# A change to a kernel

A Trainium2 kernel in Tile for eight cores. Each change is traced through the code before it is run; then its result is given, and at the end why.

## The inputs

From the reference program:

~~~python
kernel_name = 'mk_sandwich_d1_jaxref_r4_a4320f'
~~~

The reference program's inputs, by name, type and shape, before any split over the cores:

~~~text
L0_attn_x: bfloat16 [4, 1024, 256]
L0_attn_c_attn_w: bfloat16 [768, 256]
L0_attn_c_attn_b: bfloat16 [768]
L0_attn_q2l_w: bfloat16 [32, 16]
L0_attn_q2l_b: bfloat16 [32]
L0_attn_kv2l_w: bfloat16 [32, 16]
L0_attn_kv2l_b: bfloat16 [32]
L0_attn_l2o_w: bfloat16 [16, 32]
L0_attn_l2o_b: bfloat16 [16]
L0_attn_wqk_w: bfloat16 [32, 32]
L0_attn_wqk_b: bfloat16 [32]
L0_attn_cproj_w: bfloat16 [256, 256]
L0_attn_cproj_b: bfloat16 [256]
L0_ffn_w_qkv: bfloat16 [256, 768]
L0_ffn_w_o: bfloat16 [256, 256]
L0_ffn_g1: bfloat16 [256]
L0_ffn_b1: bfloat16 [256]
L0_ffn_wg: bfloat16 [256, 8]
L0_ffn_w1: bfloat16 [8, 256, 1024]
L0_ffn_bb1: bfloat16 [8, 1024]
L0_ffn_w2: bfloat16 [8, 1024, 256]
L0_ffn_bb2: bfloat16 [8, 256]
L0_ffn_g2: bfloat16 [256]
L0_ffn_b2: bfloat16 [256]
~~~

## The kernel

This version passes the check below. Parts that the changes do not touch are left out, as marked.

~~~python
import contextlib
import ml_dtypes
import numpy as np
import concourse.bass as bass
from concourse import mybir
from concourse.kernels.custom_comms.operand import DstId, remote_transfer
from concourse.libnrt import PhysicalAddress, get_dma_mask_from_physical, logical_to_physical_core_id
BF = mybir.dt.bfloat16
F32 = mybir.dt.float32
ACT = mybir.ActivationFunctionType
ALU = mybir.AluOpType
I32 = mybir.dt.int32
AX = mybir.AxisListType
P = 128
NEG = -1.0e30
LIMIT = (60.0 * 4.0) ** 2
def input_shard_spec():
    return {"L0_attn_x": (("core_a", "core_b"), None, None)}
def _consts():
    bf = ml_dtypes.bfloat16
    cols, names, off = [], {}, 0
    def add(name, a):
        nonlocal off
        full = np.zeros((P, a.shape[1]), np.float32)
        full[: a.shape[0]] = a
        names[name] = (off, a.shape[0], a.shape[1])
        off += a.shape[1]
        cols.append(full)
    i = np.arange(P)
    add("ident", np.eye(P))
    add("i32rep", np.tile(np.eye(32), (1, 8)))
# ... lines 32 to 57 left out
    add("i16rep", np.tile(np.eye(16), (1, 8)))
# ... lines 59 to 61 left out
    L, T = 32, 1024
# ... lines 63 to 73 left out
    c4, s4 = np.tile(cos, (4, 1)), np.tile(sin, (4, 1))
    cf = np.concatenate([rotT, kb, c4[:, :512], s4[:, :512], c4[:, 512:], s4[:, 512:]], 1).astype(np.float32)
    return cb, names, ncrit, cf
def _phys(logical, node):
    return logical_to_physical_core_id(logical, node, trn_type="TRN2")
def kernel(tc, ins, outs):
# ... lines 80 to 85 left out
    hh = pid % 2
    V, S, G, PE = nc.vector, nc.scalar, nc.gpsimd, nc.tensor
    mm = PE.matmul
    with contextlib.ExitStack() as st:
        cp = st.enter_context(tc.tile_pool(name="cp", bufs=1))
        wp = st.enter_context(tc.tile_pool(name="wp", bufs=2))
        ptp = st.enter_context(tc.tile_pool(name="ptp", bufs=2))
        ps_s = st.enter_context(tc.tile_pool(name="ps_s", bufs=5, space=bass.MemoryType.PSUM))
        ps_m = st.enter_context(tc.tile_pool(name="ps_m", bufs=2, space=bass.MemoryType.PSUM))
        ps_o = st.enter_context(tc.tile_pool(name="ps_o", bufs=1, space=bass.MemoryType.PSUM))
        def psm(shape, dt=F32, name="m"):
            return ps_m.tile(shape, dt, tag="m", name=name)
        def pss(shape, dt=F32, name="s"):
            return ps_s.tile(shape, dt, tag="s", name=name)
        psr = pss
        def load(shape, src, dt=BF, eng=None, name=None):
            t = cp.tile(shape, dt, name=name)
            (eng or nc.sync).dma_start(out=t[:], in_=src)
            return t
        col = lambda n: ins["L0_attn_" + n].rearrange("(n o) -> n o", o=1)
        xr = ins["L0_attn_x"][0].rearrange("(t p) c -> p t c", p=P)
        cb = cp.tile([P, cb_np.shape[1]], BF, name="cb")
        nc.sync.dma_start(out=cb[:, 0:ncrit], in_=cb_d[:, 0:ncrit])
        q2l = load([32, 16], ins["L0_attn_q2l_w"][:, :], name="q2l", eng=nc.scalar)
        kv2l = load([32, 16], ins["L0_attn_kv2l_w"][:, :], name="kv2l", eng=nc.scalar)
        x_sb = cp.tile([P, 8, 256], BF, name="x_sb")
        nc.sync.dma_start(out=x_sb[:, 0:4, :], in_=xr[:, 0:4, :])
        wqk = load([32, 32], ins["L0_attn_wqk_w"][:, :], name="wqk", eng=nc.scalar)
        C = {k: cb[0:r, o : o + n] for k, (o, r, n) in cnames.items()}
        caw = ins["L0_attn_c_attn_w"].rearrange("(j n) c -> n j c", j=3)
        wn = cp.tile([P, 3, 256], BF, name="wn")
        nc.scalar.dma_start(out=wn[:], in_=caw[bass.ds(hh * 128, 128), :, :])
        cf = cp.tile([P, cf_np.shape[1]], F32, tag="late", name="cf")
        nc.sync.dma_start(out=cf[:, 0:129], in_=cf_d[:, 0:129])
        nc.sync.dma_start(out=cf[:, 129:1153], in_=cf_d[:, 129:1153])
        bqkv = cp.tile([P, 3], BF, name="bqkv")
        cab = ins["L0_attn_c_attn_b"].rearrange("(j n) -> n j", j=3)
        nc.scalar.dma_start(out=bqkv[:], in_=cab[bass.ds(hh * 128, 128), :])
        lb = cp.tile([32, 4], BF, name="lb")
        for j, n in enumerate(("q2l_b", "kv2l_b", "wqk_b")):
            nc.scalar.dma_start(out=lb[:, j : j + 1], in_=col(n))
        l2o = load([16, 32], ins["L0_attn_l2o_w"][:, :], name="l2o", eng=nc.scalar)
        nc.scalar.dma_start(out=lb[0:16, 3:4], in_=col("l2o_b"))
        nc.sync.dma_start(out=x_sb[:, 4:8, :], in_=xr[:, 4:8, :])
        nc.sync.dma_start(out=cb[:, ncrit:], in_=cb_d[:, ncrit:])
        nc.sync.dma_start(out=cf[:, 1153:2177], in_=cf_d[:, 1153:2177])
        tabs = [(cf[:, 129:641], cf[:, 641:1153]), (cf[:, 1153:1665], cf[:, 1665:2177])]
        rotT, kb1 = cf[:, 0:128], cf[:, 128:129]
        cpw = cp.tile([P, 2, 2, 128], BF, name="cpw")
        cproj = ins["L0_attn_cproj_w"].rearrange("(o p) c -> p o c", p=P)
        nc.sync.dma_start(out=cpw[:, :, 0, :], in_=cproj[:, :, bass.ds(hh * 128, 128)])
        nc.sync.dma_start(out=cpw[:, :, 1, :], in_=cproj[:, :, bass.ds((1 - hh) * 128, 128)])
        row = lambda n: ins["L0_" + n].rearrange("(o n) -> o n", o=1).to_broadcast([P, 256])
        vecs = cp.tile([P, 4, 256], BF, name="vecs")
        cpb = load([1, 256], ins["L0_attn_cproj_b"].rearrange("(o n) -> o n", o=1), name="cpb")
        wqkv = ins["L0_ffn_w_qkv"].rearrange("(k p) (j n) -> p k j n", p=P, j=3)
        w2n = cp.tile([P, 2, 3, 128], BF, name="w2n")
        for k in range(2):
            nc.sync.dma_start(out=w2n[:, k], in_=wqkv[:, k, :, bass.ds(hh * 128, 128)])
        wo = cp.tile([P, 2, 256], BF, name="wo")
        nc.sync.dma_start(out=wo[:, 0, :], in_=ins["L0_ffn_w_o"][bass.ds(hh * 128, 128), :])
        nc.sync.dma_start(out=wo[:, 1, :], in_=ins["L0_ffn_w_o"][bass.ds((1 - hh) * 128, 128), :])
        for j, n in enumerate(("g1", "b1", "g2", "b2")):
            nc.sync.dma_start(out=vecs[:, j, :], in_=row("ffn_" + n))
        wg = load([P, 2, 8], ins["L0_ffn_wg"].rearrange("(k p) e -> p k e", p=P), name="wg")
        bb1n = load([64, 128], ins["L0_ffn_bb1"].rearrange("e (f p) -> (e f) p", p=P), name="bb1n")
        bb2 = load([8, 256], ins["L0_ffn_bb2"][:, :], name="bb2")
        w1 = cp.tile([P, 8, 2, 1024], BF, name="w1")
        w2 = cp.tile([P, 8, 8, 256], BF, name="w2")
        for e in range(8):
            nc.sync.dma_start(out=w1[:, e], in_=ins["L0_ffn_w1"][e].rearrange("(k p) f -> p k f", p=P))
            nc.sync.dma_start(out=w2[:, e], in_=ins["L0_ffn_w2"][e].rearrange("(k p) n -> p k n", p=P))
        nhalf = cp.tile([P, 8], F32, name="nhalf")
        G.memset(nhalf[:], -0.5)
        wqkT2 = cp.tile([32, 2, 64], BF, name="wqkT2")
        G.memset(wqkT2[:], 0.0)
        yo1 = [cp.tile([P, 512], BF, name=f"yo1_{c}") for c in range(2)]
        yo2 = [cp.tile([P, 256], BF, name=f"yo2_{c}") for c in range(2)]
        gath = nc.dram_tensor("gath", [2, 4, 512, 256], BF)
# ... lines 165 to 172 left out
        def arms(fn):
            for arm in tc.SwitchCoreId([mybir.EngineType.Pool], n=256):
                fn(arm, arm.logical % 8)
        def send(arm, rank_to, sem, src, dst):
            tgt = _phys(arm.logical - arm.logical % 8 + rank_to, arm.node_id_4)
            mask = get_dma_mask_from_physical(arm.pa.phys, tgt)
            pa = PhysicalAddress.from_phys(tgt)
            tcc.remote_dma_fused(
                [
                    remote_transfer(
                        dst_ids=[DstId(rid=pa.rid, pnc=pa.pnc)],
                        dma_engine_mask=mask,
                        remote_sem=sem.sem,
                        src=src,
                        dst=dst,
                    )
                ]
            )
            return bin(mask).count("1")
        def ln_stats(src_list, pool=False):
            n = len(src_list)
            mv = wp.tile([P, 4, 2], F32, tag="mv", bufs=4, name="mv")
            rs = wp.tile([P, 4], F32, tag="rs", bufs=4, name="rs")
            for i, s in enumerate(src_list):
                bs = wp.tile([P, 6], F32, tag="bs", bufs=4, name="bs")
                V.bn_stats(out=bs[:], in_=s)
                V.bn_aggr(out=mv[:, i, :], in_=bs[:])
            if pool:
                G.tensor_scalar(out=rs[:, 0:n], in0=mv[:, 0:n, 1], scalar1=1e-5, scalar2=None, op0=ALU.add)
                G.tensor_tensor(out=rs[:, 0:n], in0=rs[:, 0:n], in1=nhalf[:, 0:n], op=ALU.pow)
                return mv, rs
            v = wp.tile([P, 4], F32, tag="nv", name="nv")
            u = wp.tile([P, 4], I32, tag="nu", name="nu")
            w = wp.tile([P, 4], F32, tag="nw", name="nw")
            V.tensor_scalar(out=v[:, 0:n], in0=mv[:, 0:n, 1], scalar1=1e-5, scalar2=None, op0=ALU.add)
            V.tensor_scalar(out=u[:, 0:n], in0=v[:, 0:n].bitcast(I32), scalar1=1, scalar2=None, op0=ALU.logical_shift_right)
            V.tensor_scalar(out=w[:, 0:n], in0=mv[:, 0:n, 1], scalar1=1e-5, scalar2=-0.5, op0=ALU.add, op1=ALU.mult)
            V.tensor_scalar(out=rs[:, 0:n].bitcast(I32), in0=u[:, 0:n], scalar1=-1, scalar2=0x5F3759DF, op0=ALU.mult, op1=ALU.add)
            r, v, w = rs[:, 0:n], v[:, 0:n], w[:, 0:n]
            for _ in range(2):
                V.tensor_tensor(out=v, in0=r, in1=r, op=ALU.mult)
                V.tensor_tensor(out=v, in0=v, in1=w, op=ALU.mult)
                V.scalar_tensor_tensor(out=r, in0=v, scalar=1.5, in1=r, op0=ALU.add, op1=ALU.mult)
            return mv, rs
        def norm(dst, src, mv, rs, i, eng=None):
            (eng or V).tensor_scalar(out=dst, in0=src, scalar1=mv[:, i, 0:1], scalar2=rs[:, i : i + 1], op0=ALU.subtract, op1=ALU.mult)
        def trans4(dst, srcs, ps=None):
            t = (ps or psr)([P, 512], BF)
            for i, s in enumerate(srcs):
                PE.transpose(t[:, i * 128 : i * 128 + 128], s, C["ident"])
            V.tensor_copy(out=dst, in_=t[:, 0 : 128 * len(srcs)])
        def transpose_to(dst, src, r, n):
            t = psr([P, P], BF)
            PE.transpose(t[0:n, 0:r], src, C["ident"][0:r, 0:r])
            V.tensor_copy(out=dst, in_=t[0:n, 0:r])
        def rep(src, r, n, k):
            t = cp.tile([r, k, n], BF, name=nc.make_name("rep", add_next_id=True))
            V.tensor_copy(out=t[:], in_=src.unsqueeze(1).to_broadcast([r, k, n]))
            return t
        def blk(lhs, rhs, mask, n, name):
            t = psr([P, 256])
            mm(t[:, 0:n], lhs, rhs, start=True, stop=True)
            o = cp.tile([P, n], BF, name=name)
            V.tensor_tensor(out=o[:], in0=t[:, 0:n], in1=mask, op=ALU.mult)
            return o
        wall = cp.tile([P, 4, 2, 256], BF, tag="wall", name="wall")
        def comb(j, b, n, name):
            o = wall[:, 2 * j] if n == 256 else cp.tile([P, 2, n], BF, name=name)
# ... lines 241 to 251 left out
        f2 = lambda t: t[:].rearrange("p a b -> p (a b)")
# ... lines 253 to 256 left out
        wqkT = cp.tile([32, 32], BF, name="wqkT")
        transpose_to(wqkT[:], wqk[:], 32, 32)
        V.tensor_copy(out=wqkT2[:, :, 0:32], in_=wqkT[:].unsqueeze(1).to_broadcast([32, 2, 32]))
        wqT, wqTr = comb(0, bq, 256, "wqT")
        wkT, wkTr = comb(1, bk, 256, "wkT")
        ba = cp.tile([P, 4], F32, name="ba")
        bb = cp.tile([P, 4], F32, name="bb")
# ... lines 264 to 269 left out
        V.tensor_copy(out=ba[:], in_=t[:, 0:4])
        t = psr([P, 8])
        mm(t[:, 0:4], rotT, ba[:], start=True, stop=True)
        V.tensor_copy(out=bb[:], in_=t[:, 0:4])
        wsp = [blk(C["i32rep"][:, 0:128], f2(wqkT2), C[f"wm{p}"], 128, f"wsp{p}") for p in range(2)]
        qb = cp.tile([P, 1], F32, name="qb")
        t = psr([P, 8])
        mm(t[:, 0:1], C["islot"], lb[:, 2:3], start=True, stop=True)
        V.tensor_copy(out=qb[:], in_=t[:, 0:1])
        q1 = [cp.tile([P, 8, 512], BF, tag=f"q{c}", name=f"q1_{c}") for c in range(2)]
# ... lines 280 to 282 left out
        ka1 = cp.tile([P, 4, 1024], BF, name="ka1")
        va1 = cp.tile([P, 8, 8, 17], BF, name="va1")
        q2 = {}
        k2 = {}
        va2 = cp.tile([P, 8, 8, 17], BF, name="va2")
        xnTs = []
        def norm1(c):
            xn = wp.tile([P, 4, 256], BF, tag="xn", name="xn")
            for i2 in (0, 2):
                mv, rs = ln_stats([x_sb[:, 4 * c + i2 + i, :] for i in range(2)])
                for i in range(2):
                    norm(xn[:, i2 + i, :], x_sb[:, 4 * c + i2 + i, :], mv, rs, i)
            xnT = wp.tile([P, 2, 512], BF, tag="xT", name="xnT")
            for k in range(2):
                trans4(xnT[:, k, :], [xn[:, i, k * 128 : k * 128 + 128] for i in range(4)])
            xnTs.append(xnT)
        def qk1(c, m):
            cs = slice(c * 512, c * 512 + 512)
            xnT = xnTs[c]
            for qk, (wa, wb) in enumerate(((wqT, wqTr), (wkT, wkTr))):
                ts = []
                for w, tab, bias in ((wa, tabs[c][0], ba), (wb, tabs[c][1], bb)):
                    t = pss([P, 512], name="pj")
                    for k in range(2):
                        mm(t[:], w[:, k, m * 128 : m * 128 + 128], xnT[:, k, :], start=(k == 0), stop=(k == 1))
                    tt = wp.tile([P, 512], BF, tag="rt", bufs=3, name="rt")
                    j = 2 * qk + m
                    V.scalar_tensor_tensor(out=tt[:], in0=t[:], scalar=bias[:, j : j + 1], in1=tab, op0=ALU.add, op1=ALU.mult)
                    ts.append(tt)
                for p in range(2):
                    w = wsp[p][:] if qk == 0 else C[f"ks{p}"]
                    t = pss([P, 512], name="pj2")
                    mm(t[:], w, ts[0][:], start=True, stop=False)
                    mm(t[:], w, ts[1][:], start=False, stop=True)
                    if qk:
                        S.activation(out=ka1[:, 2 * m + p, cs], in_=t[:], func=ACT.Identity, bias=kb1)
                    else:
                        for e in range(2):
                            r = slice(64 * e, 64 * e + 64)
                            S.activation(out=q1[c][r, 4 * m + 2 * p + e, :], in_=t[r, :], func=ACT.Identity, bias=qb[r, :])
        def v1(c):
            t = psr([P, 4, 128], name="v1")
            for i in range(4):
                for k in range(2):
                    mm(t[:, i, :], xnTs[c][:, k, i * 128 : i * 128 + 128], wvT[:, k, :], start=(k == 0), stop=(k == 1))
            V.tensor_tensor(
                out=va1[:, 4 * c : 4 * c + 4, :, 0:16],
                in0=t[:].rearrange("p i (h d) -> p i h d", d=16),
                in1=bvb[:].rearrange("p (h d) -> p h d", d=16).unsqueeze(1).to_broadcast([P, 4, 8, 16]),
                op=ALU.add,
            )
        class Attn:
            def __init__(self, q, k, va, scale, shift, ids, mks):
                self.q, self.k, self.va, self.scale = q, k, va, scale
                self.shift, self.ids, self.mks = shift, ids, mks
                self.yr = {}
            def maxima(self, c, hg):
                ng = c + 1
                kk = P // len(self.ids)
                for h2 in range(0, 4, 2):
                    mx = wp.tile([P, 4, 2, 2], F32, tag="mx", name="mx")
                    for i in range(4):
                        for g in range(ng):
                            n = min(512, (4 * c + i + 1) * 128 - 512 * g)
                            tl = []
                            for e in range(2):
                                h = 4 * hg + h2 + e
                                k, b = self.k(h, 0)
                                t = pss([P, 512], name="sr")
                                tl.append((b, t))
                                mm(t[:, 0:n], self.q(c, h, 0)[:, i * 128 : i * 128 + 128], k[:, g * 512 : g * 512 + n], start=True, stop=True, skip_group_check=True)
                            if g == c:
                                for w, mk in zip(self.ids, self.mks):
                                    for b, t in tl:
                                        mm(t[:, n - 128 : n], w[b : b + kk, :], mk[b : b + kk, :], start=False, stop=True, skip_group_check=True)
                            for e, (b, t) in enumerate(tl):
                                V.tensor_reduce(out=mx[:, i, e, g : g + 1], in_=t[:, 0:n], axis=AX.X, op=ALU.max)
                            yield
                    nm = wp.tile([P, 4, 2], BF, tag="nm", name="nm")
                    V.tensor_reduce(out=nm[:], in_=mx[:, :, :, 0:ng], axis=AX.X, op=ALU.max, negate=True)
                    t = pss([2, 512], BF, name="nmT")
                    for i in range(4):
                        PE.transpose(t[:, i * 128 : i * 128 + 128], nm[:, i, :], C["ident"])
                    mr = wp.tile([2, 512], BF, tag="mr", name="mr")
                    V.tensor_copy(out=mr[:], in_=t[:])
                    for e in range(2):
                        nc.sync.dma_start(out=self.shift(c, 4 * hg + h2 + e), in_=mr[e : e + 1, :])
            def probs(self, c, hg):
                va = self.va
                if hg == 0:
                    self.yr[c] = wp.tile([P, 4, 128], BF, tag="yr", name="yr")
                yr = self.yr[c]
                nf = 4 * c
                W = nf * 512 + 1280
                doff = [nf * 512 + o for o in (0, 512, 896, 1152)]
                po = ps_o.tile([P, 4, 4, 17], F32, tag="o", name="po")
                for h2 in range(0, 4, 2):
                    pt = ptp.tile([P, 2, 4 * 512 + 1280], BF, tag="pt", name="pt")
                    off = 0
                    groups = [[(kb, 0)] for kb in range(nf)] + [[(nf, 0)], [(nf + 1, 128)], [(nf + 2, 256), (nf + 3, 384)]]
                    for grp in groups:
                        ts = [pss([P, 512], name="st") for _ in range(2)]
                        w = 0
                        for kb, q0 in grp:
                            n = 512 - q0
                            for e, t in enumerate(ts):
                                h = 4 * hg + h2 + e
                                mm(
                                    t[:, w : w + n],
                                    self.k(h, 1)[0][:, kb * 128 : kb * 128 + 128],
                                    self.q(c, h, 1)[:, q0:512],
                                    start=True,
                                    stop=True,
                                    skip_group_check=True,
                                )
                            w += n
                        for e, t in enumerate(ts):
                            S.activation(out=pt[:, e, off : off + w], in_=t[:, 0:w], func=ACT.Exp, scale=self.scale)
                        off += w
                        yield
                    for j in range(4):
                        d = pt[:, :, doff[j] : doff[j] + 128]
                        G.affine_select(out=d, in_=d, pattern=[[0, 2], [1, 128]], compare_op=ALU.is_ge, fill=0.0, base=0, channel_multiplier=-1)
                    for e in range(2):
                        for i in range(4):
                            for kb in range(nf + i + 1):
                                o = kb * 512 + i * 128 if kb < nf else doff[kb - nf] + (i - (kb - nf)) * 128
                                mm(po[:, i, h2 + e, :], pt[:, e, o : o + 128], va[:, kb, 4 * hg + h2 + e, :], start=(kb == 0), stop=(kb == nf + i))
                rc = wp.tile([P, 4, 4], F32, tag="rc", name="rc")
                V.reciprocal(out=rc[:], in_=po[:, :, :, 16])
                V.tensor_tensor(
                    out=yr[:, :, hg * 64 : hg * 64 + 64].rearrange("p i (h d) -> p i h d", d=16),
                    in0=po[:, :, :, 0:16],
                    in1=rc[:].unsqueeze(3).to_broadcast([P, 4, 4, 16]),
                    op=ALU.mult,
                )
        def shift1(c, h):
            b = 64 * (h % 2) + 32
            return q1[c][b : b + 1, h, :]
        def shift2(c, h):
            b = 32 * (h % 4) + 16
            return q2[c][b : b + 1, h // 4, :]
        rows2 = lambda h, e: slice(32 * (h % 4), 32 * (h % 4) + 16 + e)
        A1 = Attn(
            lambda c, h, e: q1[c][:, h, :], lambda h, e: (ka1[:, h // 2, :], 0), va1,
            float(32.0**-0.5), shift1, [C["ident"]], [C["mask"]],
        )
        A2 = Attn(
            lambda c, h, e: q2[c][rows2(h, e), h // 4, :], lambda h, e: (k2[0][rows2(h, e), h // 4, :], 32 * (h % 4)), va2,
            0.25, shift2, [C[f"id32_{j}"] for j in range(4)], [C[f"mk32_{j}"] for j in range(4)],
        )
        x1o = cp.tile([P, 2, 2, 256], F32, name="x1o")
        late = {}
        squares = {}
        def mid(c):
            cs = slice(c * 512, c * 512 + 512)
            yr = A1.yr[c]
            yT = wp.tile([P, 512], BF, tag="yT", name="yT")
            trans4(yT[:], [yr[:, i, :] for i in range(4)], psm)
            cnt = []
            arms(lambda arm, r: cnt.append(send(arm, r ^ 1, sems[c], yT[:], yo1[c][:])))
            tcc.wait_inc(sems[c], cnt[0], acquire=[yo1[c][:]])
            x1 = wp.tile([P, 4, 256], F32, tag="x1", bufs=1, name="x1")
            xb = wp.tile([P, 4, 256], BF, tag="xn", name="xb")
            zs = []
            for i2 in range(0, 4, 2):
                t = psm([P, 2, 256], name="z")
                for i in range(2):
                    j = slice((i2 + i) * 128, (i2 + i) * 128 + 128)
                    mm(t[:, i, :], yT[:, j], cpT[:, 0, :], start=True, stop=False)
                    mm(t[:, i, :], C["ones"][0:1, :], cpb[:], start=False, stop=False)
                    mm(t[:, i, :], yo1[c][:, j], cpT[:, 1, :], start=False, stop=True)
                    zs.append(t[:, i, :])
            def shifted(mv, rs):
                sh = wp.tile([P, 4], F32, tag="sh", name="sh")
                V.scalar_tensor_tensor(out=sh[:], in0=mv[:, :, 0], scalar=-1.0, in1=rs[:], op0=ALU.mult, op1=ALU.mult)
                return sh
            mv, rs = ln_stats(zs)
            sh = shifted(mv, rs)
            for i in range(4):
                if c == 0:
                    norm(x1[:, i, :], zs[i], mv, rs, i)
                else:
                    S.activation(out=x1[:, i, :], in_=zs[i], func=ACT.Identity, scale=rs[:, i : i + 1], bias=sh[:, i : i + 1])
            for i in range(4):
                V.tensor_tensor(out=x1[:, i, :], in0=x1[:, i, :], in1=x_sb[:, 4 * c + i, :], op=ALU.add)
            mv, rs = ln_stats([x1[:, i, :] for i in range(4)])
            sh = shifted(mv, rs)
            for i in range(4):
                if i % 2 and c == 1:
                    S.activation(out=xb[:, i, :], in_=x1[:, i, :], func=ACT.Identity, scale=rs[:, i : i + 1], bias=sh[:, i : i + 1])
                else:
                    norm(xb[:, i, :], x1[:, i, :], mv, rs, i)
            xT = wp.tile([P, 2, 512], BF, tag="xT", name="xT")
            for k in range(2):
                trans4(xT[:, k, :], [xb[:, i, k * 128 : k * 128 + 128] for i in range(4)], psm)
            sqs = []
            q2[c] = cp.tile([P, 2, 512], BF, tag=f"q{c}", name=f"q2_{c}")
            if c == 0:
                k2[0] = cp.tile([P, 2, 1024], BF, tag="wall", name="ka2")
            for j, dst in ((0, q2[c][:]), (1, k2[0][:, :, cs])):
                sq = wp.tile([P, 2, 512], BF, tag="sq", name="sq")
                sqs.append(sq)
                for m in range(2):
                    t = psm([P, 512], name="q2")
                    for k in range(2):
                        mm(t[:], w2s[:, k, j, 4 * m : 4 * m + 4, :].rearrange("p h d -> p (h d)"), xT[:, k, :], start=(k == 0), stop=(k == 1))
                    if j:
                        V.tensor_scalar(out=dst[:, m, :], in0=t[:], scalar1=kb2[:], scalar2=None, op0=ALU.add)
                    else:
                        V.tensor_copy(out=dst[:, m, :], in_=t[:])
                    S.activation(out=sq[:, m, :], in_=t[:], func=ACT.Square)
            squares[c] = sqs
            t = psm([P, 4, 128], name="v2")
            for i in range(4):
                for k in range(2):
                    mm(t[:, i, :], xT[:, k, i * 128 : i * 128 + 128], w2n[:, k, 2, :], start=(k == 0), stop=(k == 1))
            V.tensor_copy(out=va2[:, 4 * c : 4 * c + 4, :, 0:16], in_=t[:].rearrange("p i (h d) -> p i h d", d=16))
            nc.sync.dma_start(out=x1o[:, c], in_=x1[:, bass.ds(hh * 2, 2), :])
            if c == 0:
                late["hs"] = cp.tile([P, 2, 2, 256], F32, tag="late", name="hs")
            mv, rs = ln_stats([x1o[:, c, i, :] for i in range(2)], pool=True)
            for i in range(2):
                norm(late["hs"][:, c, i, :], x1o[:, c, i, :], mv, rs, i, eng=G)
        nrm = cp.tile([1, 3, 2], F32, name="nrm")
        flag = cp.tile([1, 2], mybir.dt.int32, name="flag")
        def bound(c):
            t = psm([P, 2, 4, 8], name="nq")
            for j, sq in enumerate(squares[c]):
                for i in range(4):
                    for m in range(2):
                        mm(t[:, j, i, 4 * m : 4 * m + 4], sq[:, m, i * 128 : i * 128 + 128], C["hsel"], start=True, stop=True)
            mx = wp.tile([P, 2], BF, tag="bmx", name="bmx")
            V.tensor_reduce(out=mx[:], in_=t[:].rearrange("p j i h -> p j (i h)"), axis=AX.X, op=ALU.max)
            t = psm([1, 2, 128], BF, name="nqT")
            for j in range(2):
                PE.transpose(t[:, j, :], mx[:, j : j + 1], C["ident"])
            V.tensor_reduce(out=nrm[:, c, :], in_=t[:], axis=AX.X, op=ALU.max)
            kx = nrm[:, c, 1:2]
            if c == 1:
                V.tensor_tensor(out=nrm[:, 2, 1:2], in0=nrm[:, 0, 1:2], in1=kx, op=ALU.max)
                kx = nrm[:, 2, 1:2]
            V.tensor_scalar(out=flag[:, c : c + 1], in0=nrm[:, c, 0:1], scalar1=kx, scalar2=LIMIT, op0=ALU.mult, op1=ALU.is_gt)
        def guard(c):
            v = nc.values_load(flag[0:1, c : c + 1], min_val=0, max_val=1)
            with tc.If(v > 0):
                run(A2.maxima(c, 0), A2.maxima(c, 1))
        hT = cp.tile([P, 2, 512], BF, name="hT")
        wt = cp.tile([P, 4, 8], F32, name="wt")
        gates = {}
        def post(c):
            yr = A2.yr[c]
            hs = late["hs"]
            yT = wp.tile([P, 512], BF, tag="yT", name="yT")
            trans4(yT[:], [yr[:, i, :] for i in range(4)], psm)
            cnt = []
            def fn(arm, r):
                o = 256 * (1 - r % 2)
                cnt.append(send(arm, r ^ 1, sems[2 + c], yT[:, o : o + 256], yo2[c][:]))
            arms(fn)
            own = wp.tile([P, 256], BF, tag="own", name="own")
            nc.sync.dma_start(out=own[:], in_=yT[:, bass.ds(hh * 256, 256)])
            tcc.wait_inc(sems[2 + c], cnt[0], acquire=[yo2[c][:]])
            for i in range(2):
                t = psm([P, 512], name="o")
                mm(t[:, 0:256], own[:, i * 128 : i * 128 + 128], wo[:, 0, :], start=True, stop=False)
                mm(t[:, 0:256], yo2[c][:, i * 128 : i * 128 + 128], wo[:, 1, :], start=False, stop=True)
                V.tensor_tensor(out=hs[:, c, i, :], in0=t[:, 0:256], in1=hs[:, c, i, :], op=ALU.add)
            mv, rs = ln_stats([hs[:, c, i, :] for i in range(2)], pool=(c == 1))
            lg = wp.tile([P, 2, 8], F32, tag="lg", name="lg")
            em = wp.tile([P, 2, 8], F32, tag="em", name="em")
            gates[c] = (lg, em)
            for i in range(2):
                h = hs[:, c, i, :]
                norm(h, h, mv, rs, i)
                V.tensor_tensor(out=h, in0=h, in1=vecs[:, 0, :], op=ALU.mult)
                V.tensor_tensor(out=h, in0=h, in1=vecs[:, 1, :], op=ALU.add)
                hb = wp.tile([P, 2, 256], BF, tag="hb", name="hb")
                V.tensor_copy(out=hb[:, 0, :], in_=h)
                V.tensor_tensor(out=hb[:, 1, :], in0=h, in1=hb[:, 0, :], op=ALU.subtract)
                q = (2 * c + i) * 128
                t = psm([P, 2, 2, 128], BF)
                for a in range(2):
                    for k in range(2):
                        PE.transpose(t[:, a, k, :], hb[:, a, k * 128 : k * 128 + 128], C["ident"])
                V.tensor_copy(out=hT[:, :, q : q + 128], in_=t[:, 0])
                hl = wp.tile([P, 2, 128], BF, tag="hl", name="hl")
                V.tensor_copy(out=hl[:], in_=t[:, 1])
                t = psm([P, 8])
                for k in range(2):
                    mm(t[:], hT[:, k, q : q + 128], wg[:, k, :], start=(k == 0), stop=False)
                for k in range(2):
                    mm(t[:], hl[:, k, :], wg[:, k, :], start=False, stop=(k == 1))
                V.tensor_copy(out=lg[:, i, :], in_=t[:])
                m8 = wp.tile([P, 8], F32, tag="m8", name="m8")
                V.max(out=m8[:], in_=lg[:, i, :])
                nm1 = wp.tile([P, 1], F32, tag="nm1", name="nm1")
                V.tensor_scalar(out=nm1[:], in0=m8[:, 0:1], scalar1=m8[:, 1:2], scalar2=-0.5, op0=ALU.add, op1=ALU.mult)
                V.tensor_scalar(out=em[:, i, :], in0=lg[:, i, :], scalar1=m8[:, 1:2], scalar2=0.5, op0=ALU.is_ge, op1=ALU.mult)
                V.tensor_scalar(out=lg[:, i, :], in0=lg[:, i, :], scalar1=nm1[:], scalar2=None, op0=ALU.add)
        def gate(c):
            hs = late["hs"]
            lg, em = gates[c]
            e = wp.tile([P, 2, 8], F32, tag="e", name="e")
            S.activation(out=e[:], in_=lg[:], func=ACT.Tanh)
            V.scalar_tensor_tensor(out=wt[:, 2 * c : 2 * c + 2, :], in0=e[:], scalar=1.0, in1=em[:], op0=ALU.add, op1=ALU.mult)
            for i in range(2):
                h = hs[:, c, i, :]
                w_ = wt[:, 2 * c + i, :]
                wb = wp.tile([P, 8], BF, tag="wb", name="wb")
                V.tensor_copy(out=wb[:], in_=w_)
                t = psm([8, P], BF)
                PE.transpose(t[:], wb[:], C["ident"])
                wT = wp.tile([8, P], BF, tag="wT", name="wT")
                V.tensor_copy(out=wT[:], in_=t[:])
                t = psm([P, 256])
                mm(t[:], wT[:], bb2[:], start=True, stop=True)
                V.tensor_tensor(out=h, in0=t[:], in1=h, op=ALU.add)
        def run(*gens):
            for g in gens:
                for _ in g:
                    pass
        def merge(a, b, na, nb):
            live = [(a, na), (b, nb)]
            while live:
                for g, n in list(live):
                    for _ in range(n):
                        if next(g, live) is live:
                            live.remove((g, n))
                            break
        def chain(*gens):
            for g in gens:
                yield from g
        def once(*fns):
            for fn in fns:
                fn()
                yield
        norm1(0)
        qk1(0, 0)
        norm1(1)
        merge(A1.maxima(0, 0), once(lambda: qk1(0, 1)), 3, 1)
        l2oT = cp.tile([32, 16], BF, name="l2oT")
        transpose_to(l2oT[:], l2o[:], 16, 32)
        rlo = rep(l2oT[:], 32, 16, 8)
        bv = blk(f2(rk), f2(rlo), C["bm16"], 128, "bv")
        wvT, _ = comb(2, bv, 128, "wvT")
        bvrow = cp.tile([1, 128], BF, name="bvrow")
        t = psr([P, P])
        mm(t[0:1, :], bqkv[:, 2:3], bv[:], start=True, stop=False)
        mm(t[0:1, :], lb[:, 1:2], f2(rlo), start=False, stop=False)
        mm(t[0:1, :], lb[0:16, 3:4], C["i16rep"], start=False, stop=True)
        V.tensor_copy(out=bvrow[:], in_=t[0:1, :])
        t = psr([P, P])
        mm(t[:], C["ones"][0:1, :], bvrow[:], start=True, stop=True)
        bvb = cp.tile([P, 128], F32, name="bvb")
        V.tensor_copy(out=bvb[:], in_=t[:])
        G.memset(va1[:, :, :, 16], 1.0)
        v1(0)
        merge(A1.maxima(0, 1), once(lambda: qk1(1, 0)), 3, 1)
        merge(A1.maxima(1, 0), chain(A1.probs(0, 0), once(lambda: qk1(1, 1), lambda: v1(1)), A1.probs(0, 1)), 1, 1)
        w2s = cp.tile([P, 2, 2, 8, 32], BF, name="w2s")
        G.memset(w2s[:], 0.0)
        G.memset(va2[:, :, :, 16], 1.0)
        for j in range(2):
            tc.keep_in_program_order(V.tensor_copy(out=w2s[:, :, j, :, 0:16], in_=w2n[:, :, j, :].rearrange("p k (h d) -> p k h d", d=16)))
        kb2 = cp.tile([P, 1], F32, name="kb2")
        kbi = cp.tile([P, 4], F32, name="kbi")
        G.iota(kbi[:], pattern=[[-32, 4]], base=-16, channel_multiplier=1, allow_small_or_imprecise_dtypes=True)
        V.tensor_scalar(out=kbi[:], in0=kbi[:], scalar1=0.0, scalar2=None, op0=ALU.is_equal)
        V.tensor_reduce(out=kb2[:], in_=kbi[:], axis=AX.X, op=ALU.add)
        cpT = cp.tile([P, 2, 256], BF, name="cpT")
        for k in range(2):
            trans4(cpT[:, k, :], [cpw[:, o, k, :] for o in range(2)])
        bb1 = cp.tile([P, 8, 8], BF, name="bb1")
        transpose_to(bb1[:].rearrange("p e f -> p (e f)"), bb1n[:], 64, 128)
        merge(A1.maxima(1, 1), A1.probs(1, 0), 1, 1)
        run(A1.probs(1, 1))
        mid(0)
        bound(0)
        mid(1)
        bound(1)
        guard(0)
        run(A2.probs(0, 0), A2.probs(0, 1))
        guard(1)
        res = cp.tile([P, 2, 2, 256], BF, name="res")
        def moe(c, experts):
            acc = late["hs"][:, c]
            for e in experts:
                h1 = wp.tile([P, 8, 256], BF, tag="h1", name="h1")
                for f2 in range(0, 8, 2):
                    t = pss([P, 2, 256], name="e1")
                    for f in range(2):
                        for k in range(2):
                            mm(t[:, f, :], w1[:, e, k, (f2 + f) * 128 : (f2 + f) * 128 + 128], hT[:, k, c * 256 : c * 256 + 256], start=(k == 0), stop=(k == 1))
                    for f in range(2):
                        S.activation(out=h1[:, f2 + f, :], in_=t[:, f, :], func=ACT.Gelu_apprx_tanh, bias=bb1[:, e, f2 + f : f2 + f + 1])
                te = pss([P, 2, 256], name="e2")
                for i in range(2):
                    t = te[:, i, :]
                    for f in range(8):
                        mm(t, h1[:, f, i * 128 : i * 128 + 128], w2[:, e, f, :], start=(f == 0), stop=(f == 7))
                    V.scalar_tensor_tensor(out=acc[:, i, :], in0=t, scalar=wt[:, 2 * c + i, e : e + 1], in1=acc[:, i, :], op0=ALU.mult, op1=ALU.add)
        cnt = {}
        def tail(c):
            for i in range(2):
                a = late["hs"][:, c, i, :]
                mv, rs = ln_stats([a])
                norm(a, a, mv, rs, 0)
                V.tensor_tensor(out=a, in0=a, in1=vecs[:, 2, :], op=ALU.mult)
                V.tensor_tensor(out=a, in0=a, in1=vecs[:, 3, :], op=ALU.add)
                mv, rs = ln_stats([a])
                norm(a, a, mv, rs, 0)
                V.tensor_tensor(out=res[:, c, i, :], in0=a, in1=x1o[:, c, i, :], op=ALU.add)
            def fin(arm, r):
                dst = gath[c, r // 2, (r % 2) * 256 : (r % 2) * 256 + 256, :].rearrange("(t p) n -> p t n", p=P)
                cnt[r] = send(arm, 0, sems[4 + c], res[:, c], dst)
            arms(fin)
        def store(c):
            with tc.If(pid == 0):
                tcc.wait_inc(sems[4 + c], sum(cnt.values()), acquire=[gath[c]])
                for b in range(4):
                    nc.sync.dma_start(
                        out=out[b, c * 512 : c * 512 + 512, :].rearrange("(p x) n -> p (x n)", p=P),
                        in_=gath[c, b].rearrange("(p x) n -> p (x n)", p=P),
                    )
        with tc.manual_schedule(engines={mybir.EngineType.Activation}):
            post(0)
            run(A2.probs(1, 0), A2.probs(1, 1))
            gate(0)
            post(1)
            moe(0, range(0, 6))
            gate(1)
            moe(0, range(6, 8))
            moe(1, range(8))
        tail(0)
        store(0)
# ... lines 719 to 721 left out
~~~

## The check

Each version is built for the chip and then run in the instruction-level simulator with its race detector on. The run must end, and the outputs must be finite and agree with the reference within bounds. A version can fail by a data race, a semaphore race, a deadlock, NaN or inf, wrong values, a read of memory that it has not written, or a refusal by the build. The simulator fills memory that was never written with NaN and refuses most reads of bytes that still belong to an earlier tile. Tile gives a tile its slot at its first write; tiles of one tag take their slots in the order in which the code first writes them, while other ready work may be reordered; a deadlock over slots is found when the kernel is built.

## Change 1, to the kernel above

~~~diff
--- before.py
+++ after.py
@@ -114,7 +114,7 @@
         C = {k: cb[0:r, o : o + n] for k, (o, r, n) in cnames.items()}
         caw = ins["L0_attn_c_attn_w"].rearrange("(j n) c -> n j c", j=3)
         wn = cp.tile([P, 3, 256], BF, name="wn")
-        nc.scalar.dma_start(out=wn[:], in_=caw[bass.ds(hh * 128, 128), :, :])
+        nc.sync.dma_start(out=wn[:], in_=caw[bass.ds(hh * 128, 128), :, :])
         cf = cp.tile([P, cf_np.shape[1]], F32, tag="late", name="cf")
         nc.sync.dma_start(out=cf[:, 0:129], in_=cf_d[:, 0:129])
         nc.sync.dma_start(out=cf[:, 129:1153], in_=cf_d[:, 129:1153])
@@ -137,7 +137,9 @@
         nc.sync.dma_start(out=cpw[:, :, 1, :], in_=cproj[:, :, bass.ds((1 - hh) * 128, 128)])
         row = lambda n: ins["L0_" + n].rearrange("(o n) -> o n", o=1).to_broadcast([P, 256])
         vecs = cp.tile([P, 4, 256], BF, name="vecs")
-        cpb = load([1, 256], ins["L0_attn_cproj_b"].rearrange("(o n) -> o n", o=1), name="cpb")
+        cpb = cp.tile([1, 512], BF, name="cpb")
+        for j in range(2):
+            nc.sync.dma_start(out=cpb[:, 256 * j : 256 * j + 256], in_=ins["L0_attn_cproj_b"].rearrange("(o n) -> o n", o=1))
         wqkv = ins["L0_ffn_w_qkv"].rearrange("(k p) (j n) -> p k j n", p=P, j=3)
         w2n = cp.tile([P, 2, 3, 128], BF, name="w2n")
         for k in range(2):
@@ -221,6 +223,18 @@
             for i, s in enumerate(srcs):
                 PE.transpose(t[:, i * 128 : i * 128 + 128], s, C["ident"])
             V.tensor_copy(out=dst, in_=t[:, 0 : 128 * len(srcs)])
+        xnTs = []
+        def norm1(c):
+            xn = wp.tile([P, 4, 256], BF, tag="xn", name="xn")
+            for i2 in (0, 2):
+                mv, rs = ln_stats([x_sb[:, 4 * c + i2 + i, :] for i in range(2)])
+                for i in range(2):
+                    norm(xn[:, i2 + i, :], x_sb[:, 4 * c + i2 + i, :], mv, rs, i)
+            xnT = wp.tile([P, 2, 512], BF, tag="xT", name="xnT")
+            for k in range(2):
+                trans4(xnT[:, k, :], [xn[:, i, k * 128 : k * 128 + 128] for i in range(4)])
+            xnTs.append(xnT)
+        norm1(0)
         def transpose_to(dst, src, r, n):
             t = psr([P, P], BF)
             PE.transpose(t[0:n, 0:r], src, C["ident"][0:r, 0:r])
@@ -285,17 +299,6 @@
         q2 = {}
         k2 = {}
         va2 = cp.tile([P, 8, 8, 17], BF, name="va2")
-        xnTs = []
-        def norm1(c):
-            xn = wp.tile([P, 4, 256], BF, tag="xn", name="xn")
-            for i2 in (0, 2):
-                mv, rs = ln_stats([x_sb[:, 4 * c + i2 + i, :] for i in range(2)])
-                for i in range(2):
-                    norm(xn[:, i2 + i, :], x_sb[:, 4 * c + i2 + i, :], mv, rs, i)
-            xnT = wp.tile([P, 2, 512], BF, tag="xT", name="xnT")
-            for k in range(2):
-                trans4(xnT[:, k, :], [xn[:, i, k * 128 : k * 128 + 128] for i in range(4)])
-            xnTs.append(xnT)
         def qk1(c, m):
             cs = slice(c * 512, c * 512 + 512)
             xnT = xnTs[c]
@@ -307,7 +310,12 @@
                         mm(t[:], w[:, k, m * 128 : m * 128 + 128], xnT[:, k, :], start=(k == 0), stop=(k == 1))
                     tt = wp.tile([P, 512], BF, tag="rt", bufs=3, name="rt")
                     j = 2 * qk + m
-                    V.scalar_tensor_tensor(out=tt[:], in0=t[:], scalar=bias[:, j : j + 1], in1=tab, op0=ALU.add, op1=ALU.mult)
+                    if c == 1 and bias is bb:
+                        tb = wp.tile([P, 512], BF, tag="rtb", name="rtb")
+                        S.activation(out=tb[:], in_=t[:], func=ACT.Identity, bias=bias[:, j : j + 1])
+                        G.tensor_tensor(out=tt[:], in0=tb[:], in1=tab, op=ALU.mult)
+                    else:
+                        V.scalar_tensor_tensor(out=tt[:], in0=t[:], scalar=bias[:, j : j + 1], in1=tab, op0=ALU.add, op1=ALU.mult)
                     ts.append(tt)
                 for p in range(2):
                     w = wsp[p][:] if qk == 0 else C[f"ks{p}"]
@@ -434,52 +442,62 @@
         x1o = cp.tile([P, 2, 2, 256], F32, name="x1o")
         late = {}
         squares = {}
-        def mid(c):
-            cs = slice(c * 512, c * 512 + 512)
+        M = {}
+        def mid_send(c):
             yr = A1.yr[c]
+            zs = []
+            for i2 in range(2):
+                t = psm([P, 2, 256], name="z")
+                mm(t[:].rearrange("p i n -> p (i n)"), C["ones"][0:1, :], cpb[:], start=True, stop=True, skip_group_check=True)
+                zs.append(t)
             yT = wp.tile([P, 512], BF, tag="yT", name="yT")
-            trans4(yT[:], [yr[:, i, :] for i in range(4)], psm)
+            trans4(yT[:], [yr[:, i, :] for i in range(4)])
             cnt = []
             arms(lambda arm, r: cnt.append(send(arm, r ^ 1, sems[c], yT[:], yo1[c][:])))
             tcc.wait_inc(sems[c], cnt[0], acquire=[yo1[c][:]])
+            M[c] = (zs, yT)
+        def shifted(mv, rs):
+            sh = wp.tile([P, 4], F32, tag="sh", name="sh")
+            V.scalar_tensor_tensor(out=sh[:], in0=mv[:, :, 0], scalar=-1.0, in1=rs[:], op0=ALU.mult, op1=ALU.mult)
+            return sh
+        def norm4(c, dst, src, mv, rs):
+            if c == 1:
+                sh = shifted(mv, rs)
+            for i in range(4):
+                if c == 1 and i % 2:
+                    S.activation(out=dst[:, i, :], in_=src[i], func=ACT.Identity, scale=rs[:, i : i + 1], bias=sh[:, i : i + 1])
+                else:
+                    norm(dst[:, i, :], src[i], mv, rs, i)
+        def mid_ln(c):
+            zt, yT = M[c]
             x1 = wp.tile([P, 4, 256], F32, tag="x1", bufs=1, name="x1")
             xb = wp.tile([P, 4, 256], BF, tag="xn", name="xb")
             zs = []
-            for i2 in range(0, 4, 2):
-                t = psm([P, 2, 256], name="z")
-                for i in range(2):
-                    j = slice((i2 + i) * 128, (i2 + i) * 128 + 128)
-                    mm(t[:, i, :], yT[:, j], cpT[:, 0, :], start=True, stop=False)
-                    mm(t[:, i, :], C["ones"][0:1, :], cpb[:], start=False, stop=False)
-                    mm(t[:, i, :], yo1[c][:, j], cpT[:, 1, :], start=False, stop=True)
-                    zs.append(t[:, i, :])
-            def shifted(mv, rs):
-                sh = wp.tile([P, 4], F32, tag="sh", name="sh")
-                V.scalar_tensor_tensor(out=sh[:], in0=mv[:, :, 0], scalar=-1.0, in1=rs[:], op0=ALU.mult, op1=ALU.mult)
-                return sh
+            for i in range(4):
+                z = zt[i // 2][:, i % 2, :]
+                j = slice(i * 128, i * 128 + 128)
+                mm(z, yT[:, j], cpT[:, 0, :], start=False, stop=True, skip_group_check=True)
+                mm(z, yo1[c][:, j], cpT[:, 1, :], start=False, stop=True, skip_group_check=True)
+                zs.append(z)
             mv, rs = ln_stats(zs)
-            sh = shifted(mv, rs)
-            for i in range(4):
-                if c == 0:
-                    norm(x1[:, i, :], zs[i], mv, rs, i)
-                else:
-                    S.activation(out=x1[:, i, :], in_=zs[i], func=ACT.Identity, scale=rs[:, i : i + 1], bias=sh[:, i : i + 1])
+            norm4(c, x1, zs, mv, rs)
             for i in range(4):
                 V.tensor_tensor(out=x1[:, i, :], in0=x1[:, i, :], in1=x_sb[:, 4 * c + i, :], op=ALU.add)
-            mv, rs = ln_stats([x1[:, i, :] for i in range(4)])
-            sh = shifted(mv, rs)
-            for i in range(4):
-                if i % 2 and c == 1:
-                    S.activation(out=xb[:, i, :], in_=x1[:, i, :], func=ACT.Identity, scale=rs[:, i : i + 1], bias=sh[:, i : i + 1])
-                else:
-                    norm(xb[:, i, :], x1[:, i, :], mv, rs, i)
+            x1s = [x1[:, i, :] for i in range(4)]
+            mv, rs = ln_stats(x1s)
+            norm4(c, xb, x1s, mv, rs)
+            nc.sync.dma_start(out=x1o[:, c], in_=x1[:, bass.ds(hh * 2, 2), :])
+            M[c] = xb
+        def mid_qk(c):
+            cs = slice(c * 512, c * 512 + 512)
+            xb = M[c]
             xT = wp.tile([P, 2, 512], BF, tag="xT", name="xT")
             for k in range(2):
                 trans4(xT[:, k, :], [xb[:, i, k * 128 : k * 128 + 128] for i in range(4)], psm)
-            sqs = []
             q2[c] = cp.tile([P, 2, 512], BF, tag=f"q{c}", name=f"q2_{c}")
             if c == 0:
                 k2[0] = cp.tile([P, 2, 1024], BF, tag="wall", name="ka2")
+            sqs = []
             for j, dst in ((0, q2[c][:]), (1, k2[0][:, :, cs])):
                 sq = wp.tile([P, 2, 512], BF, tag="sq", name="sq")
                 sqs.append(sq)
@@ -487,18 +505,20 @@
                     t = psm([P, 512], name="q2")
                     for k in range(2):
                         mm(t[:], w2s[:, k, j, 4 * m : 4 * m + 4, :].rearrange("p h d -> p (h d)"), xT[:, k, :], start=(k == 0), stop=(k == 1))
+                    S.activation(out=sq[:, m, :], in_=t[:], func=ACT.Square)
                     if j:
                         V.tensor_scalar(out=dst[:, m, :], in0=t[:], scalar1=kb2[:], scalar2=None, op0=ALU.add)
                     else:
                         V.tensor_copy(out=dst[:, m, :], in_=t[:])
-                    S.activation(out=sq[:, m, :], in_=t[:], func=ACT.Square)
             squares[c] = sqs
+            M[c] = xT
+        def mid_v(c):
+            xT = M[c]
             t = psm([P, 4, 128], name="v2")
             for i in range(4):
                 for k in range(2):
                     mm(t[:, i, :], xT[:, k, i * 128 : i * 128 + 128], w2n[:, k, 2, :], start=(k == 0), stop=(k == 1))
             V.tensor_copy(out=va2[:, 4 * c : 4 * c + 4, :, 0:16], in_=t[:].rearrange("p i (h d) -> p i h d", d=16))
-            nc.sync.dma_start(out=x1o[:, c], in_=x1[:, bass.ds(hh * 2, 2), :])
             if c == 0:
                 late["hs"] = cp.tile([P, 2, 2, 256], F32, tag="late", name="hs")
             mv, rs = ln_stats([x1o[:, c, i, :] for i in range(2)], pool=True)
@@ -617,10 +637,7 @@
             for fn in fns:
                 fn()
                 yield
-        norm1(0)
         qk1(0, 0)
-        norm1(1)
-        merge(A1.maxima(0, 0), once(lambda: qk1(0, 1)), 3, 1)
         l2oT = cp.tile([32, 16], BF, name="l2oT")
         transpose_to(l2oT[:], l2o[:], 16, 32)
         rlo = rep(l2oT[:], 32, 16, 8)
@@ -637,9 +654,9 @@
         bvb = cp.tile([P, 128], F32, name="bvb")
         V.tensor_copy(out=bvb[:], in_=t[:])
         G.memset(va1[:, :, :, 16], 1.0)
-        v1(0)
-        merge(A1.maxima(0, 1), once(lambda: qk1(1, 0)), 3, 1)
-        merge(A1.maxima(1, 0), chain(A1.probs(0, 0), once(lambda: qk1(1, 1), lambda: v1(1)), A1.probs(0, 1)), 1, 1)
+        norm1(1)
+        merge(A1.maxima(0, 0), once(lambda: qk1(0, 1), lambda: v1(0)), 2, 1)
+        merge(A1.maxima(0, 1), chain(once(lambda: qk1(1, 0)), A1.probs(0, 0)), 1, 1)
         w2s = cp.tile([P, 2, 2, 8, 32], BF, name="w2s")
         G.memset(w2s[:], 0.0)
         G.memset(va2[:, :, :, 16], 1.0)
@@ -655,33 +672,41 @@
             trans4(cpT[:, k, :], [cpw[:, o, k, :] for o in range(2)])
         bb1 = cp.tile([P, 8, 8], BF, name="bb1")
         transpose_to(bb1[:].rearrange("p e f -> p (e f)"), bb1n[:], 64, 128)
+        merge(A1.maxima(1, 0), chain(A1.probs(0, 1), once(lambda: qk1(1, 1), lambda: v1(1))), 1, 1)
+        mid_send(0)
+        mid_ln(0)
+        mid_qk(0)
+        mid_v(0)
+        bound(0)
         merge(A1.maxima(1, 1), A1.probs(1, 0), 1, 1)
-        run(A1.probs(1, 1))
-        mid(0)
-        bound(0)
-        mid(1)
-        bound(1)
         guard(0)
         run(A2.probs(0, 0), A2.probs(0, 1))
-        guard(1)
-        res = cp.tile([P, 2, 2, 256], BF, name="res")
+        post(0)
+        run(A1.probs(1, 1))
+        res = cp.tile([P, 2, 2, 256], BF, tag="wall", name="res")
+        H1 = {}
+        def up(c, e):
+            h1 = H1[c, e] = wp.tile([P, 8, 256], BF, tag="h1", name="h1")
+            for f2 in range(0, 8, 2):
+                t = pss([P, 2, 256], name="e1")
+                for f in range(2):
+                    for k in range(2):
+                        mm(t[:, f, :], w1[:, e, k, (f2 + f) * 128 : (f2 + f) * 128 + 128], hT[:, k, c * 256 : c * 256 + 256], start=(k == 0), stop=(k == 1))
+                for f in range(2):
+                    S.activation(out=h1[:, f2 + f, :], in_=t[:, f, :], func=ACT.Gelu_apprx_tanh, bias=bb1[:, e, f2 + f : f2 + f + 1])
+        def down(c, e):
+            acc = late["hs"][:, c]
+            h1 = H1.pop((c, e))
+            te = pss([P, 2, 256], name="e2")
+            for i in range(2):
+                t = te[:, i, :]
+                for f in range(8):
+                    mm(t, h1[:, f, i * 128 : i * 128 + 128], w2[:, e, f, :], start=(f == 0), stop=(f == 7))
+                V.scalar_tensor_tensor(out=acc[:, i, :], in0=t, scalar=wt[:, 2 * c + i, e : e + 1], in1=acc[:, i, :], op0=ALU.mult, op1=ALU.add)
         def moe(c, experts):
-            acc = late["hs"][:, c]
             for e in experts:
-                h1 = wp.tile([P, 8, 256], BF, tag="h1", name="h1")
-                for f2 in range(0, 8, 2):
-                    t = pss([P, 2, 256], name="e1")
-                    for f in range(2):
-                        for k in range(2):
-                            mm(t[:, f, :], w1[:, e, k, (f2 + f) * 128 : (f2 + f) * 128 + 128], hT[:, k, c * 256 : c * 256 + 256], start=(k == 0), stop=(k == 1))
-                    for f in range(2):
-                        S.activation(out=h1[:, f2 + f, :], in_=t[:, f, :], func=ACT.Gelu_apprx_tanh, bias=bb1[:, e, f2 + f : f2 + f + 1])
-                te = pss([P, 2, 256], name="e2")
-                for i in range(2):
-                    t = te[:, i, :]
-                    for f in range(8):
-                        mm(t, h1[:, f, i * 128 : i * 128 + 128], w2[:, e, f, :], start=(f == 0), stop=(f == 7))
-                    V.scalar_tensor_tensor(out=acc[:, i, :], in0=t, scalar=wt[:, 2 * c + i, e : e + 1], in1=acc[:, i, :], op0=ALU.mult, op1=ALU.add)
+                up(c, e)
+                down(c, e)
         cnt = {}
         def tail(c):
             for i in range(2):
@@ -705,14 +730,25 @@
                         out=out[b, c * 512 : c * 512 + 512, :].rearrange("(p x) n -> p (x n)", p=P),
                         in_=gath[c, b].rearrange("(p x) n -> p (x n)", p=P),
                     )
+        with tc.manual_schedule(engines={mybir.EngineType.PE, mybir.EngineType.Activation}):
+            mid_send(1)
+            gate(0)
+            up(0, 0)
+            mid_ln(1)
+            for e in range(3):
+                up(0, e + 1)
+                down(0, e)
+            mid_qk(1)
+            down(0, 3)
+            bound(1)
+            mid_v(1)
+            moe(0, [4])
+        guard(1)
         with tc.manual_schedule(engines={mybir.EngineType.Activation}):
-            post(0)
             run(A2.probs(1, 0), A2.probs(1, 1))
-            gate(0)
             post(1)
-            moe(0, range(0, 6))
+            moe(0, range(5, 8))
             gate(1)
-            moe(0, range(6, 8))
             moe(1, range(8))
         tail(0)
         store(0)
~~~

### Trace

1. The diff, hunk by hunk.
- `wn` load: moves from the scalar queue to the sync queue.
- `cpb`: `[1, 256]` becomes `[1, 512]`, filled by two DMAs (pool `cp`).
- `norm1` and `xnTs`: moved up after `trans4`, with `norm1(0)` called there (tags `xn`, `xT`, `s`).
- `qk1`: for `c == 1` and `bias is bb`, goes through `tb` (new tag `rtb`), one Activation and one GpSimd multiply.
- `mid` is split into `mid_send`, `mid_ln`, `mid_qk`, `mid_v`. `z` tiles (tag `m`) now start with a bias matmul in `mid_send`, and the `yT` transposes use tag `s`.
- Squares are moved before the copies, and the `x1o` DMA goes into `mid_ln`.
- Main sequence: `norm1(1)`, `v1`, `qk1` and the maxima/probs merges are reordered. `mid_*(0)`, `bound(0)`, `guard(0)`, `A2.probs(0, *)` and `post(0)` come before `A1.probs(1, 1)`.
- `res` takes tag `wall`. `moe` is split into `up` and `down` with dictionary `H1`.
- A new manual schedule over PE and Activation runs `mid_send(1)` to `moe(0, [4])`. The second block loses `post(0)` and `gate(0)`.

2. The load hunks. `wn` has the same source and destination on another HWDGE queue. For `cpb`, j = 0 writes columns 0..255 and j = 1 writes 256..511, so all 512 are written before the bias matmul. That matmul has lhsT `C["ones"][0:1, :]` and N = 512, which is one 2 KiB bank of fp32. The Trainium skill allows 512 columns per matmul. Closed.

3. Is every name ready at the early `norm1(0)`? `x_sb`, `C["ident"]`, `ln_stats`, `norm`, `trans4` and `psr` are all defined above it. `x_sb[:, 0:4, :]` is loaded by `nc.sync.dma_start(out=x_sb[:, 0:4, :], in_=xr[:, 0:4, :])`. Closed.

4. The `rtb` branch. `S.activation(out=tb[:], in_=t[:], ...bias=bias[:, j : j + 1])` reads PSUM on ScalarE and writes SBUF. `G.tensor_tensor` reads `tb` (bf16, SBUF) and `tab` (fp32, a slice of `cf`, SBUF), so GpSimd never touches PSUM. The result is (t + bias) * tab as before, with one extra bf16 rounding. Pool growth: 2 × 1024 B for `rtb` and 512 B for `cpb`, less 2048 B because `res` leaves its own slot; the net is 512 B. The total cannot be formed because lines are left out. Closed.

5. Does the reordered attention read anything unwritten? `maxima(0, 0)` needs q heads 0..3, given by `qk1(0, 0)` (m = 0). `maxima(0, 1)` needs `qk1(0, 1)`, drained in the previous merge. `probs(0, 0)` needs `v1(0)`, also in that merge. `qk1(1, 0)` is drained before `maxima(1, 0)`, and `qk1(1, 1)` and `v1(1)` before `maxima(1, 1)` and `probs(1, 0)`. `bvb` and `wvT` are made before `v1(0)`. Closed.

6. Shared single slots. Tag `late`: `hs` is first written in `mid_v(0)`, and the last `cf` users are in `qk1(1, 1)`, earlier. Tag `wall`: `k2[0]` is written in `mid_qk(0)`, after the last `wqT`/`wkT` reads in `qk1(1, 1)`; `res` is written in `tail`, after the last `A2.probs`. Tag `q0`: `q2[0]` follows `A1.probs(0, 1)`. Tag `q1`: `q2[1]` follows `A1.probs(1, 1)`. Closed (`comb` is partly left out; its shown line puts only n == 256 into `wall`).

7. Two-slot SBUF tags. `h1`: `up(0, 0)`, `up(0, 1)`, `down(0, 0)`, `up(0, 2)`, `down(0, 1)`, `up(0, 3)`, `down(0, 2)`, `down(0, 3)`. At most two are live. `xT`: `xnTs[0]` is done after `v1(0)`, before `mid_qk(0)` takes the third. `sq`: two per `mid_qk`, consumed by `bound` before the next pair. `yr`: A1's 0, A1's 1, A2's 0, A2's 1; each third request finds the first already consumed. Closed.

8. Accumulation in `z`. The bias matmul with `start=True` clears the bank's bits and sets all 512 columns. Later matmuls with `start=False` add where bits are set, as the Trainium skill describes for PSUM. Sum: bias + own half + peer half, as before. Closed for values.

9. The tag `m` slots. `ps_m` has `bufs=2`, and the diff leaves it so. `mid_send` runs `for i2 in range(2): t = psm([P, 2, 256], name="z")` and writes each tile, so it takes both slots. They are read in `mid_ln` by `ln_stats(zs)` and `norm4`, after the `start=False` matmuls. Question: does anything ask for tag `m` between the two?
For c = 0: `mid_send(0)` transposes with `trans4(yT[:], ...)`, which defaults to `psr` = `pss` (tag `s`). `mid_ln(0)` follows directly and takes no new `m` tile. `mid_qk(0)` asks for `m` only after both z tiles have had their last readers issued. Closed for c = 0.

10. For c = 1 the code is `mid_send(1)`, `gate(0)`, `up(0, 0)`, `mid_ln(1)`. `up` uses `pss`. `gate` is unchanged and, for i = 0, runs `t = psm([8, P], BF)` then `PE.transpose(t[:], wb[:], C["ident"])`. This is a third `m` tile while z0 and z1 hold both slots; it needs z0 or z1 released.
z0's release waits on all its accessors, including `mm(z, yT[:, j], cpT[:, 0, :], start=False, ...)`, the `yo1` matmul and the normalising reads in `mid_ln(1)`, and z1's release likewise.

11. Could the scheduler run those z matmuls first? The block is `tc.manual_schedule(engines={mybir.EngineType.PE, mybir.EngineType.Activation})`, so PE keeps written order: bias z0, bias z1, four transposes of `yT`, the `gate(0)` transpose, ..., then the `mid_ln(1)` matmuls. The `gate(0)` transpose stands ahead of the matmuls that must run before its slot is freed. The cycle is: gate transpose → slot of z0 or z1 → readers of that tile → `mid_ln(1)` matmuls → (PE order) gate transpose. No timing breaks it, and step 9's case has no such interleaving.

12. Remaining places. In the same block `mid_qk(1)`, `bound(1)` and `mid_v(1)` take `m` tiles one after another with their readers on V and S. `down(0, 3)` uses `pss`. In the second block `post(1)` and `gate(1)` have no live z tiles. Semaphores: `sems[1]` still has one send and one `wait_inc`, and `post(0)` keeps `sems[2]`. No further fault.

13. Weighing. The certain fault is the slot cycle over tag `m` in `gate(0)` between `mid_send(1)` and `mid_ln(1)`. Slots are settled when the kernel is built, so it should be met before any run. Forecast: a deadlock found at build.

Verdict before the run: it deadlocks (chance of passing: 4 in 100).

### Result

The version deadlocked.

~~~text
concourse.bass_interp.DeadlockException: Deadlock detected!
Tile m_3204 (needed by I-3205, InstMatmult from kernel.py::615) is waiting for a slot of tag 'm' (without tag= or offset=, a tile's tag is its name) of pool 'ps_m' (bufs=2); all of that tag's slots are held by z_2930, z_2932.
If the tiles on a line above must be live at the same time, raise bufs= for their tag or give some of them another tag.
Core 0, ins I-3207, InstTensorCopy from kernel.py::617 deadlocked waiting for instruction I-3205, InstMatmult from kernel.py::615 to complete in instruction I-3207
Core 0, ins I-3209, InstMatmult from kernel.py::619 deadlocked waiting for instruction I-3207, InstTensorCopy from kernel.py::617 to complete in instruction I-3209
Core 0, ins I-3209, InstMatmult from kernel.py::619 deadlocked waiting for instruction I-3205, InstMatmult from kernel.py::615 to start in instruction I-3209
Core 0, ins I-3210, InstTensorTensor from kernel.py::620 deadlocked waiting for instruction I-3209, InstMatmult from kernel.py::619 to complete in instruction I-3210
Core 0, ins I-3210, InstTensorTensor from kernel.py::620 deadlocked waiting for instruction I-3205, InstMatmult from kernel.py::615 to start in instruction I-3210
Core 0, ins I-3214, InstMatmult from kernel.py::615 deadlocked waiting for instruction I-3209, InstMatmult from kernel.py::619 to start in instruction I-3214
Core 0, ins I-3216, InstTensorCopy from kernel.py::617 deadlocked waiting for instruction I-3214, InstMatmult from kernel.py::615 to complete in instruction I-3216
Core 0, ins I-3216, InstTensorCopy from kernel.py::617 deadlocked waiting for instruction I-3207, InstTensorCopy from kernel.py::617 to start in instruction I-3216
Core 0, ins I-3216, InstTensorCopy from kernel.py::617 deadlocked waiting for instruction I-3209, InstMatmult from kernel.py::619 to start in instruction I-3216
Core 0, ins I-3218, InstMatmult from kernel.py::619 deadlocked waiting for instruction I
~~~

## Trying a fix

Steps 10 and 11 found it: `m_3204` is `t = psm([8, P], BF)` of `gate(0)`, I-3205 its transpose, and `z_2930`, `z_2932` are the tiles of `mid_send(1)`. Both `psm` tiles of `gate` need another tag; tag `s` keeps `gate(0)` where the change put it. The message is cut.

~~~diff
--- before.py
+++ after.py
@@ -612,9 +612,9 @@
                 wb = wp.tile([P, 8], BF, tag="wb", name="wb")
                 V.tensor_copy(out=wb[:], in_=w_)
-                t = psm([8, P], BF)
+                t = pss([8, P], BF)
                 PE.transpose(t[:], wb[:], C["ident"])
                 wT = wp.tile([8, P], BF, tag="wT", name="wT")
                 V.tensor_copy(out=wT[:], in_=t[:])
-                t = psm([P, 256])
+                t = pss([P, 256])
                 mm(t[:], wT[:], bb2[:], start=True, stop=True)
                 V.tensor_tensor(out=h, in0=t[:], in1=h, op=ALU.add)
~~~

Between `mid_send(1)` and the z matmuls, `gate(0)`, `up(0, 0)` and the `yT` transposes now all use tag `s`, so nothing there asks for `m`. Each new `s` tile is read by VectorE before PE needs a later one, and five slots serve them; a tile fits one bank, so PSUM does not grow. A second fault may still hide in the reordered slots, in left-out lines or in the `rtb` rounding, but the recount finds none. Chance of passing: 84 in 100.

The patched version passed the check.

The pass confirms that both slots of tag `m` can stay with the z tiles until `mid_ln(1)`; it is a simulator result, not run on a chip. The patch cures the fault and keeps the change's order. `gate` now shares the five `s` slots with `up`, in `gate(1)` too. "Each new `s` tile is read by VectorE before PE needs a later one" fails for the bias tile: no printed line makes the next transpose wait for that tile's `V.tensor_tensor`.

## Why change 1 failed

The deciding rule, that a tile holds its slot until its accessors are done, comes from the message and the Tile rules. The manual schedule adds the fixed PE order.

Before the change, `mid` wrote the z tiles, finished their matmuls and issued the reads that normalise them before it asked for another `m` tile, and `gate(0)` was called only after `mid(1)` had been written in full.

On a chip. The build stops while the instructions are being ordered, so no program exists and nothing reaches a chip.

The trace in hindsight. The forecast of a deadlock was right. Steps 10 and 11 decided it, and both hold: the third `m` tile in `gate(0)`, and PE order placing its transpose before the `mid_ln(1)` matmuls. Step 6 rests partly on left-out lines of `comb`, as it says, and step 4 forms no total.

The message confirms what step 9 states and how step 10 answers its question. The patched version keeps the order of calls that the other steps closed, the early `post(0)` and the `h1` interleaving included, and the check met no fault in them.

To carry over. When a change splits a function so that its tiles stay live across the split, list every tile of the same tag that code placed in between asks for, and compare those that must be live at once, the split tiles included, with `bufs`, above all where a manual schedule fixes the order of the engine that must free the slot.
